# Splitting the GLA projections, their PSUM copies, the value matmuls and the key scaling into separately callable pieces on TensorE, ScalarE and VectorE

A Trainium2 kernel in raw Bass, reviewed for correctness before it was run.

## The reference

~~~python
import numpy as np
import jax
import jax.numpy as jnp
def _softmax(x, axis=-1):
    return jax.nn.softmax(x, axis=axis)
def _gelu(x):
    return jax.nn.gelu(x, approximate=True)
def _silu(x):
    return jax.nn.silu(x)
def _sigmoid(x):
    return jax.nn.sigmoid(x)
def _layernorm(x, axis=-1, eps=1e-05):
    m = jnp.mean(x, axis=axis, keepdims=True)
    v = jnp.var(x, axis=axis, keepdims=True)
    return (x - m) / jnp.sqrt(v + eps)
def _scatter_add(tgt, idx, src, axis=0):
    return tgt.at[idx].add(src)
def _segment_sum(src, seg, n):
    return jax.ops.segment_sum(src, seg, n)
kernel_name = 'mk_decoder_preln_d1_seqx_r8_8a3939'
def setup_inputs(seed: int=0):
    np.random.seed(seed)
    _w = jnp.asarray
    def _rec_inputs():
        import jax
        import jax.numpy as jnp
        _rk = jax.random.key(seed)
        x = 7.22e-05 + 1 * jax.random.normal(jax.random.fold_in(_rk, 1), (64, 64, 128), jnp.float32)
        _lenS = 64 - jax.random.randint(jax.random.fold_in(_rk, 7), (64,), 0, max(1, 64 // 4) + 1, jnp.int32)
        _lenS2 = 64 - jax.random.randint(jax.random.fold_in(_rk, 8), (64,), 0, max(1, 64 // 4) + 1, jnp.int32)
        _ctx_1024P = jax.random.normal(jax.random.fold_in(_rk, 11), (64, 16, 128), jnp.float32)
        _ctx_1024c = jax.random.dirichlet(jax.random.fold_in(_rk, 511), 0.3 * jnp.ones((16,), jnp.float32), (64, 64))
        _ctx_1024t = jnp.einsum('bsk,bkd->bsd', _ctx_1024c, _ctx_1024P)
        _ctx_1024t = _ctx_1024t * jax.lax.rsqrt(jnp.mean(jnp.square(_ctx_1024t)) + 1e-12) * 0.953939
        ctx_1024 = 4.13588e-05 + 0.999923 * (_ctx_1024t + 0.3 * jax.random.normal(jax.random.fold_in(_rk, 611), (64, 64, 128), jnp.float32))
        _validS = jnp.arange(64)[None, :] < _lenS[:, None]
        _validS2 = jnp.arange(64)[None, :] < _lenS2[:, None]
        _causal = jnp.tril(jnp.ones((64, 64), dtype=bool))
        mask_1_bf0 = jnp.logical_not(jnp.ones((1,), dtype=bool))
        return (x, ctx_1024, mask_1_bf0)
    x, ctx_1024, mask_1_bf0 = _rec_inputs()
    def _L0_attn_setup():
        import jax, jax.numpy as jnp
        import numpy as np
        NUM_HEADS = 8
        D_CONV = 4
        NORMALIZER = 16.0
        LN_EPS = 1e-05
        def _causal_dwconv_silu(x, w):
            xt = jnp.transpose(x, (0, 2, 1))
            y = jax.lax.conv_general_dilated(xt, w[:, None, :], window_strides=(1,), padding=[(w.shape[1] - 1, 0)], feature_group_count=x.shape[-1], dimension_numbers=('NCH', 'OIH', 'NCH'))
            return jnp.transpose(jax.nn.silu(y), (0, 2, 1))
        def _gla(q, k, v, gk, scale):
            B, H, L, Dk = q.shape
            Dv = v.shape[-1]
            def step(S, inp):
                qt, kt, vt, gt = inp
                S = S * jnp.exp(gt)[..., None] + kt[..., None] * vt[..., None, :]
                ot = jnp.einsum('bhk,bhkv->bhv', qt * scale, S)
                return (S, ot)
            mv = lambda a: jnp.moveaxis(a, 2, 0)
            S0 = jnp.zeros((B, H, Dk, Dv), q.dtype)
            _, o = jax.lax.scan(step, S0, (mv(q), mv(k), mv(v), mv(gk)))
            return jnp.moveaxis(o, 0, 2)
        key = jax.random.key(seed)
        ks = jax.random.split(key, 9)
        B, L, E = (4, 256, 128)
        dk = E // 2
        return {'x': jax.random.normal(ks[0], (B, L, E), jnp.float32), 'conv_w': jax.random.normal(ks[1], (E, D_CONV), jnp.float32) * 0.3, 'wq': jax.random.normal(ks[2], (E, dk), jnp.float32) * 0.02, 'wkg': jax.random.normal(ks[3], (E, dk), jnp.float32) * 0.02, 'wv': jax.random.normal(ks[4], (E, E), jnp.float32) * 0.02, 'wg': jax.random.normal(ks[5], (E, E), jnp.float32) * 0.02, 'bg': jax.random.normal(ks[6], (E,), jnp.float32) * 0.02, 'wout': jax.random.normal(ks[7], (E, E), jnp.float32) * 0.02, 'aug_balance': jax.random.normal(ks[8], (dk,), jnp.float32) * 0.1}
    _L0_attn_all = _L0_attn_setup()
    _L0_attn_in = {k: v for k, v in _L0_attn_all.items() if k in ('conv_w', 'wq', 'wkg', 'wv', 'wg', 'bg', 'wout', 'aug_balance')}
    del _L0_attn_all
    def _L0_xattn_setup():
        import jax, jax.numpy as jnp
        import numpy as np
        EMBED_DIM = 128
        N_HEAD = 16
        D_K = EMBED_DIM // N_HEAD
        key = jax.random.key(seed)
        kq, kk, kv, kwq, kwk, kwv, kwo = jax.random.split(key, 7)
        B, S, E = (4, 256, EMBED_DIM)
        scale = 1.0 / np.sqrt(E)
        return {'Q': jax.random.normal(kq, (B, S, E), dtype=jnp.float32), 'K': jax.random.normal(kk, (B, S, E), dtype=jnp.float32), 'V': jax.random.normal(kv, (B, S, E), dtype=jnp.float32), 'mask': jnp.zeros((1,), dtype=jnp.bool_), 'Wq': jax.random.normal(kwq, (E, E), dtype=jnp.float32) * scale, 'Wk': jax.random.normal(kwk, (E, E), dtype=jnp.float32) * scale, 'Wv': jax.random.normal(kwv, (E, E), dtype=jnp.float32) * scale, 'Wo': jax.random.normal(kwo, (E, E), dtype=jnp.float32) * scale}
    _L0_xattn_all = _L0_xattn_setup()
    _L0_xattn_in = {k: v for k, v in _L0_xattn_all.items() if k in ('Wq', 'Wk', 'Wv', 'Wo')}
    del _L0_xattn_all
    def _L0_ffn_setup():
        import jax, jax.numpy as jnp
        import numpy as np
        CAPACITY_RATIO = 0.75
        key = jax.random.key(seed)
        k1, k2, k3 = jax.random.split(key, 3)
        B, L, D = (4, 1024, 128)
        x = jax.random.normal(k1, (B, L, D), dtype=jnp.float32)
        w_router = jax.random.normal(k2, (D,), dtype=jnp.float32) * 0.02
        w_block = jax.random.normal(k3, (D, D), dtype=jnp.float32) * 0.02
        return {'x': x, 'w_router': w_router, 'w_block': w_block}
    _L0_ffn_all = _L0_ffn_setup()
    _L0_ffn_in = {k: v for k, v in _L0_ffn_all.items() if k in ('w_router', 'w_block')}
    del _L0_ffn_all
    return {'x': x, 'ctx_1024': ctx_1024, 'mask_1_bf0': mask_1_bf0, 'L0_attn_conv_w': _L0_attn_in['conv_w'], 'L0_attn_wq': _L0_attn_in['wq'], 'L0_attn_wkg': _L0_attn_in['wkg'], 'L0_attn_wv': _L0_attn_in['wv'], 'L0_attn_wg': _L0_attn_in['wg'], 'L0_attn_bg': _L0_attn_in['bg'], 'L0_attn_wout': _L0_attn_in['wout'], 'L0_attn_aug_balance': _L0_attn_in['aug_balance'], 'L0_xattn_Wq': _L0_xattn_in['Wq'], 'L0_xattn_Wk': _L0_xattn_in['Wk'], 'L0_xattn_Wv': _L0_xattn_in['Wv'], 'L0_xattn_Wo': _L0_xattn_in['Wo'], 'L0_ffn_w_router': _L0_ffn_in['w_router'], 'L0_ffn_w_block': _L0_ffn_in['w_block']}
def reference(x, ctx_1024, mask_1_bf0, L0_attn_conv_w, L0_attn_wq, L0_attn_wkg, L0_attn_wv, L0_attn_wg, L0_attn_bg, L0_attn_wout, L0_attn_aug_balance, L0_xattn_Wq, L0_xattn_Wk, L0_xattn_Wv, L0_xattn_Wo, L0_ffn_w_router, L0_ffn_w_block):
    import jax
    import jax.numpy as jnp
    def _L0_attn_ref(x, conv_w, wq, wkg, wv, wg, bg, wout, aug_balance):
        import jax, jax.numpy as jnp
        import numpy as np
        NUM_HEADS = 8
        D_CONV = 4
        NORMALIZER = 16.0
        LN_EPS = 1e-05
        def _causal_dwconv_silu(x, w):
            xt = jnp.transpose(x, (0, 2, 1))
            y = jax.lax.conv_general_dilated(xt, w[:, None, :], window_strides=(1,), padding=[(w.shape[1] - 1, 0)], feature_group_count=x.shape[-1], dimension_numbers=('NCH', 'OIH', 'NCH'))
            return jnp.transpose(jax.nn.silu(y), (0, 2, 1))
        def _gla(q, k, v, gk, scale):
            B, H, L, Dk = q.shape
            Dv = v.shape[-1]
            def step(S, inp):
                qt, kt, vt, gt = inp
                S = S * jnp.exp(gt)[..., None] + kt[..., None] * vt[..., None, :]
                ot = jnp.einsum('bhk,bhkv->bhv', qt * scale, S)
                return (S, ot)
            mv = lambda a: jnp.moveaxis(a, 2, 0)
            S0 = jnp.zeros((B, H, Dk, Dv), q.dtype)
            _, o = jax.lax.scan(step, S0, (mv(q), mv(k), mv(v), mv(gk)))
            return jnp.moveaxis(o, 0, 2)
        B, L, E = x.shape
        H = NUM_HEADS
        xc = _causal_dwconv_silu(x, conv_w)
        q = xc @ wq
        kg = xc @ wkg
        v = xc @ wv
        g = xc @ wg + bg
        gk = jax.nn.log_sigmoid(kg) / NORMALIZER
        k = 1.0 - jnp.exp(gk)
        dkh = q.shape[-1] // H
        to_heads = lambda t: t.reshape(B, L, H, -1).transpose(0, 2, 1, 3)
        qh, kh, vh, gkh = (to_heads(q), to_heads(k), to_heads(v), to_heads(gk))
        scale = dkh ** (-0.5)
        o = _gla(qh, kh, vh, gkh, scale)
        aug = aug_balance.reshape(H, dkh)
        aug_w = jnp.einsum('bhld,hd,bhld->bhl', qh, aug, kh)
        o = o + jax.nn.sigmoid(aug_w[..., None] * vh)
        mu = o.mean(-1, keepdims=True)
        var = o.var(-1, keepdims=True)
        o = (o - mu) * jax.lax.rsqrt(var + LN_EPS)
        o = o.transpose(0, 2, 1, 3).reshape(B, L, E)
        return jax.nn.silu(g) * o @ wout
    def _L0_xattn_ref(Q, K, V, mask, Wq, Wk, Wv, Wo):
        import jax, jax.numpy as jnp
        import numpy as np
        EMBED_DIM = 128
        N_HEAD = 16
        D_K = EMBED_DIM // N_HEAD
        B, S, E = Q.shape
        H, Dk = (N_HEAD, D_K)
        q = (Q @ Wq.T).reshape(B, S, H, Dk).transpose(0, 2, 1, 3)
        k = (K @ Wk.T).reshape(B, S, H, Dk).transpose(0, 2, 1, 3)
        v = (V @ Wv.T).reshape(B, S, H, Dk).transpose(0, 2, 1, 3)
        scores = jnp.einsum('bhqd,bhkd->bhqk', q, k) / jnp.sqrt(jnp.float32(Dk))
        attn = jax.nn.softmax(scores, axis=-1)
        ctx = jnp.einsum('bhqk,bhkd->bhqd', attn, v)
        ctx = ctx.transpose(0, 2, 1, 3).reshape(B, S, E)
        return ctx @ Wo.T
    def _L0_ffn_ref(x, w_router, w_block):
        import jax, jax.numpy as jnp
        import numpy as np
        CAPACITY_RATIO = 0.75
        B, L, D = x.shape
        k = max(1, int(L * CAPACITY_RATIO))
        scores = jnp.einsum('bld,d->bl', x, w_router)
        _, top_idx = jax.lax.top_k(scores, k)
        selected = jnp.take_along_axis(x, top_idx[:, :, None], axis=1)
        processed = jax.nn.gelu(jnp.einsum('bkd,de->bke', selected, w_block))
        batch_idx = jnp.arange(B)[:, None]
        out = x.at[batch_idx, top_idx].set(processed)
        return out
    x = x + _L0_attn_ref(_layernorm(x, axis=-1), L0_attn_conv_w, L0_attn_wq, L0_attn_wkg, L0_attn_wv, L0_attn_wg, L0_attn_bg, L0_attn_wout, L0_attn_aug_balance)
    x = x + _L0_xattn_ref(_layernorm(x, axis=-1), ctx_1024, ctx_1024, mask_1_bf0, L0_xattn_Wq, L0_xattn_Wk, L0_xattn_Wv, L0_xattn_Wo)
    x = x + _L0_ffn_ref(_layernorm(x, axis=-1), L0_ffn_w_router, L0_ffn_w_block)
    return x
_drawn_inputs = setup_inputs
def setup_inputs(seed=0):
    import zlib
    import numpy as np
    out = dict(_drawn_inputs(seed))
    spreads = {}
    factors = {'L0_attn_wkg': 8.0,
     'L0_attn_wv': 3.014,
     'L0_attn_wg': 3.005,
     'L0_attn_bg': 3.731,
     'L0_attn_wout': 3.02,
     'L0_attn_aug_balance': 8.0}
    for name, (base, spread) in spreads.items():
        noise = np.random.default_rng([zlib.crc32(name.encode()), seed]).standard_normal(out[name].shape)
        drawn = base * np.exp(spread * noise) if base else spread * noise
        out[name] = jnp.asarray(drawn.astype(out[name].dtype))
    for name, factor in factors.items():
        out[name] = (out[name] * factor).astype(out[name].dtype)
    return out
~~~

## The kernel before

This version passed the check below.

Parts that the change does not touch are left out, as marked.

~~~python
import concourse.bass as bass
from concourse import mybir
from contextlib import ExitStack
def decoder_layer(
    nc: bass.Bass,
    x: bass.AP, ctx_in: bass.AP, conv_w: bass.AP, wq: bass.AP, wkg: bass.AP, wv: bass.AP, wg: bass.AP,
    bg: bass.AP, wout: bass.AP, aug: bass.AP, WqT: bass.AP, WkT: bass.AP, WvT: bass.AP, WoT: bass.AP,
    w_router: bass.AP, w_block: bass.AP, out: bass.AP,
):
    fp32 = mybir.dt.float32
    bf16 = mybir.dt.bfloat16
    u32 = mybir.dt.uint32
    ALU = mybir.AluOpType
    ACT = mybir.ActivationFunctionType
    AX = mybir.AxisListType
    B, L, E = x.shape
    P = 128
    TPG = 4
    NT = B * L // P
    NG = NT // TPG
    GT = TPG * P
    SEQ = GT // L
    DK = wq.shape[1]
    H = 8
    DKH, DVH = DK // H, E // H
    XH = 16
    XD = E // XH
    NB = 2 * H
    KH = TPG * L
    TAPS = conv_w.shape[1]
    PADL = TAPS - 1 + L
    CH = 8
    NCH = L // CH
    REF = CH // 2 - 1
    NORMALIZER = 16.0
    LEAST_LOG = -20.0 * NORMALIZER
    EPS = 1e-5
    KEEP = max(1, int(L * 0.75))
    GELU_C, GELU_A = 0.7978845608028654, 0.044715
    PAIRS = XH // 2
    VC = XD + 1
# ... lines 42 to 45 left out
    with stack:
        def sb(name, cols, dt=fp32, parts=P):
            return stack.enter_context(nc.sbuf_tensor(name, [parts, cols], dt))
        def sem(name):
            return stack.enter_context(nc.semaphore(name))
# ... lines 51 to 129 left out
        def ps(name, cols):
            return stack.enter_context(nc.psum_tensor(name, [P, cols], fp32))
        PA0, PA1, AT = ps("PA0", 512), ps("PA1", 512), ps("AT", 1024)
        S, PT, PB = ps("S", 1024), ps("PT", 512), ps("PB", 512)
# ... lines 134 to 137 left out
        s_st1, s_mv1, s_ve1, s_rs1, s_xn1 = (sem(n) for n in ("s_st1", "s_mv1", "s_ve1", "s_rs1", "s_xn1"))
        s_xT, s_xpad, s_conv, s_th1, s_xc = (sem(n) for n in ("s_xT", "s_xpad", "s_conv", "s_th1", "s_xc"))
        s_QK, s_V, s_Gt, s_qk, s_vt = (sem(n) for n in ("s_QK", "s_V", "s_Gt", "s_qk", "s_vt"))
        s_ab, s_ex, s_ln, s_lsig, s_decay, s_key = (
            sem(n) for n in ("s_ab", "s_ex", "s_ln", "s_lsig", "s_decay", "s_key"))
        s_lclip, s_G, s_dq, s_dr, s_drc = (sem(n) for n in ("s_lclip", "s_G", "s_dq", "s_dr", "s_drc"))
        s_eq, s_ek, s_er, s_qs, s_ke, s_qkp, s_kc = (
# ... lines 145 to 169 left out
        WEIGHTS = [(wq_s, wq), (wkg_s, wkg), (wv_s, wv), (wg_s, wg), (wout_s, wout), (WqT_s, WqT),
                   (WkT_s, WkT), (WvT_s, WvT), (WoT_s, WoT), (wblk_s, w_block), (conv_s, conv_w),
                   (wr_s, w_router), (bg_s, bg), (aug_s, None)]
        W_IN = 16 * (len(WEIGHTS) + 1)
# ... lines 174 to 179 left out
        FIRST, LAST = 2, NG - 3
# ... lines 181 to 189 left out
        def _(sp):
# ... lines 191 to 201 left out
            def values_to_blocks(g):
# ... lines 203 to 205 left out
                for half in range(2):
                    for w in range(2):
                        src = vt[L * half:L * half + L, :].rearrange("p (j w f) -> p j w f", j=2, w=2)[:, :, w, :]
                        sp.dma_start(v_bdv[L * w:L * w + L, :, half, w, :], src).then_inc(s_vbd, 16)
            def keys_to_blocks(g, part):
                copied = held(g + 1)
                if not isinstance(g, int) or g > 0:
                    scored = held(TPG * g - 2 + 2 * part)
                    sp.wait_ge(s_S, scored)
                sp.wait_ge(s_kx, copied)
                cols = slice(GT // 2 * part, GT // 2 * part + GT // 2)
                for h in range(XH):
                    sp.dma_start(k_bdv[8 * h:8 * h + 8, h, cols], kx[8 * h:8 * h + 8, cols]).then_inc(s_kbd[part], 16)
            def store(g):
                ready = held(g + 1)
# ... lines 221 to 344 left out
                    route(c)
                if has(b):
                    group_norm(b)
                if has(c):
                    route2(c)
                if has(a):
                    keys(a)
                if has(c):
                    result(c)
                if has(b):
                    norm_b2(b)
                if has(a + 1):
                    norm_a(a + 1)
            steps(pool, step)
        @block.tensor
        def _(pe):
            def to_features(dst, src):
                for i in range(TPG):
                    last = nc.tensor.transpose(dst[:, P * i:P * i + P], src[:, P * i:P * i + P], ident[:, :])
                return last
            def transpose_x(g):
                pe.wait_ge(s_xn1, g + 1)
                pe.wait_ge(s_z, g)
                to_features(PA0, xn1).then_inc(s_xT, 1)
            def transpose_ctx(g):
                pe.wait_ge(c_in, 16 * (g + 1))
                pe.wait_ge(s_o, g + 1)
                to_features(PA1, c_s).then_inc(s_CT, 1)
            def context_keys(g):
                pe.wait_ge(s_cT, g + 1)
                pe.wait_ge(s_at, 2 * (g + 1))
                nc.tensor.matmul(AT1, WkT_s[:, :], cT[:, :], start=True, stop=True).then_inc(s_KX, 1)
            def context_values(g):
                pe.wait_ge(s_cT, g + 1)
                pe.wait_ge(s_exp, TPG * g)
                for b in range(SEQ):
                    for half in range(2):
                        last = nc.tensor.matmul(S[L * half:L * half + L, E * b:E * b + E], cT[:, L * b:L * b + L],
                                                WvT_s[:, :], start=True, stop=True)
                last.then_inc(s_VX, 1)
            def project(g):
                xc_h = xcT[:, :].rearrange("p (i x t) -> p i x t", i=TPG, x=2)
                pe.wait_ge(s_xc, g + 1)
                pe.wait_ge(s_xpad, g + 1)
                for n, w in enumerate((wq_s, wkg_s)):
                    for half in range(2):
                        last = nc.tensor.matmul(PA0[L * half:L * half + L, KH * n:KH * n + KH], w[:, :],
                                                xc_h[:, :, half, :], start=True, stop=True)
                last.then_inc(s_QK, 1)
                pe.wait_ge(s_cT, g)
                for i in range(TPG):
                    last = nc.tensor.matmul(PA1[:, E * i:E * i + E], xcT[:, P * i:P * i + P], wv_s[:, :],
                                            start=True, stop=True)
                last.then_inc(s_V, 1)
                pe.wait_ge(s_at, 2 * g)
                nc.tensor.matmul(AT0, wg_s[:, :], xcT[:, :], start=True, stop=True).then_inc(s_Gt, 1)
            def aug_weights(g):
                pe.wait_ge(s_qkp, g + 1)
                pe.wait_ge(s_og, g)
                for i in range(TPG):
                    for half in range(2):
                        last = nc.tensor.matmul(PA0[L * half:L * half + L, H * i:H * i + H],
                                                qkp[:, L * i:L * i + L], aug_sel[:, H * half:H * half + H],
                                                start=True, stop=True)
                last.then_inc(s_AUG, 1)
            def scores(g, j):
                pe.wait_ge(s_kc, TPG * g + 2 * j + 2)
                if j == 0:
                    pe.wait_ge(s_qbd, 16 * NB * (g + 1))
                    pe.wait_ge(s_gh, g + 1)
                    pe.wait_ge(s_kx, g)
                else:
                    pe.wait_ge(s_at, 2 * g + j)
                for c in range(NCH):
                    for w in range(2):
                        i = 2 * j + w
                        last = nc.tensor.matmul(AT[L * w:L * w + L, c * NB * CH:(c + 1) * NB * CH],
                                                kc_m[:, i, c, :],
                                                q_bdv[:, :, L * i + CH * c:L * i + CH * c + CH],
                                                start=True, stop=True)
                last.then_inc(s_AT, 1)
            def attend(g, j, heads=range(H)):
                pe.wait_ge(s_at, 2 * g + j + 1)
                if j == 0 and heads[0] == 0:
                    pe.wait_ge(s_vbd, 64 * (g + 1))
                    pe.wait_ge(s_x1, g)
                o_v = PA1[:, :].rearrange("p (j w f) -> p j w f", j=2, w=2)
                for h in heads:
                    for half in range(2):
                        n = H * half + h
                        last = nc.tensor.matmul(o_v[L * half:L * half + L, j, :, DVH * h:DVH * h + DVH],
                                                at_m[:, j, n, :], v_bdv[:, j, half, :, DVH * h:DVH * h + DVH],
                                                start=True, stop=True)
                if heads[-1] == H - 1:
                    last.then_inc(s_AV, 1)
            def transpose_o(g):
                pe.wait_ge(s_on, g + 1)
                pe.wait_ge(s_qk, upto(g + 2))
                to_features(PA0, on).then_inc(s_OT, 1)
            def gla_out(g):
                pe.wait_ge(s_og, g + 1)
                pe.wait_ge(s_vt, upto(g + 2))
                for i in range(TPG):
                    last = nc.tensor.matmul(PA1[:, E * i:E * i + E], ogT[:, P * i:P * i + P], wout_s[:, :],
                                            start=True, stop=True)
                last.then_inc(s_Y, 1)
            def queries(g):
                pe.wait_ge(s_xn2, g + 1)
                pe.wait_ge(s_cxT, g)
                to_features(PT, xn2).then_inc(s_T2, 1)
            def queries2(g):
                pe.wait_ge(s_xT2, g + 1)
                pe.wait_ge(s_x2, g)
                nc.tensor.matmul(PB[:, :], WqT_s[:, :], xT2[:, :], start=True, stop=True).then_inc(s_Q, 1)
            def x_scores(g, i):
                if i == 0:
                    pe.wait_ge(s_qT, g + 1)
                    pe.wait_ge(s_kbd[0], 16 * XH * (g + 1))
                    pe.wait_ge(s_vx, g + 1)
                else:
                    pe.wait_ge(s_exp, TPG * g + i)
                if i == TPG // 2:
                    pe.wait_ge(s_kbd[1], 16 * XH * (g + 1))
                hh = XH // 2
                for n in range(2):
                    for half in range(2):
                        b = 2 * i + half
                        last = nc.tensor.matmul(S[L * half:L * half + L, 512 * n:512 * n + 512],
                                                qT[:, L * b:L * b + L],
                                                k_bdv[:, hh * n:hh * n + hh, L * b:L * b + L], start=True, stop=False,
                                                skip_group_check=True)
                last.then_inc(s_S, 1)
            def less_max(g, i):
                pe.wait_ge(s_max, TPG * g + i + 1)
# ... lines 479 to 484 left out
            def x_attend(g, i, n):
# ... lines 486 to 488 left out
                pe.wait_ge(s_prT, 2 * (TPG * g + i) + n)
                if i == 0 and n == 0:
                    pe.wait_ge(s_rall, g)
                for p in range(hp):
# ... lines 493 to 501 left out
                        pe.wait_ge(s_yh, g)
                for p in range(hp * n, hp * n + hp):
                    for half in range(2):
                        last = nc.tensor.matmul(PB[L * half:L * half + L, 2 * VC * p:2 * VC * p + 2 * VC],
                                                prT_v[:, p, L * half:L * half + L], v_xv[:, 2 * i + half, p, :],
                                                start=True, stop=True)
                last.then_inc(s_PV, 1)
            def x_out(g):
                pe.wait_ge(s_cx, TPG * g + TPG)
                pe.wait_ge(s_prT, 2 * TPG * (g + 1))
                to_features(PT, cx).then_inc(s_CX, 1)
            def x_out2(g):
                pe.wait_ge(s_cxT, g + 1)
                for i in range(TPG):
                    last = nc.tensor.matmul(PB[:, E * i:E * i + E], cxT[:, P * i:P * i + P], WoT_s[:, :],
                                            start=True, stop=True)
                last.then_inc(s_WO, 1)
            def transpose_x2(g):
                pe.wait_ge(s_xn3, g + 1)
                pe.wait_ge(s_xT2, upto(g + 2))
                to_features(PT, xn3).then_inc(s_T3, 1)
            def ffn(g):
                pe.wait_ge(s_xT3, g + 1)
                x_h = xT3[:, :].rearrange("p (i x t) -> p i x t", i=TPG, x=2)
                for half in range(2):
                    last = nc.tensor.matmul(PT[L * half:L * half + L, 0:KH], wr_rep[:, :], x_h[:, :, half, :],
                                            start=True, stop=True)
                last.then_inc(s_RT, 1)
                pe.wait_ge(s_qT, upto(g + 2))
                for i in range(TPG):
                    last = nc.tensor.matmul(PB[:, E * i:E * i + E], xT3[:, P * i:P * i + P], wblk_s[:, :],
                                            start=True, stop=True)
                last.then_inc(s_FF, 1)
            pe.wait_ge(w_in, W_IN)
            pe.wait_ge(consts2, 10)
            pe.wait_ge(derived, 1)
            def step(n):
                a, b, c = n + 2, n + 1, n - 1
                A, B_, N, C = has(a), has(b), has(n), has(c)
                if B_:
                    attend(b, 1, range(H // 2))
                if N:
                    x_scores(n, 0)
                if B_:
                    attend(b, 1, range(H // 2, H))
                if N:
                    less_max(n, 0)
                if A:
                    transpose_x(a)
                if C:
                    transpose_x2(c)
                if N:
                    x_scores(n, 1)
                if B_:
                    transpose_ctx(b)
                if C:
                    ffn(c)
                if N:
                    less_max(n, 1)
                    x_attend(n, 0, 0)
                if B_:
                    context_keys(b)
                if N:
                    x_scores(n, 2)
                    x_attend(n, 0, 1)
                    x_values(n, 0, 0)
                    less_max(n, 2)
                    x_attend(n, 1, 0)
                    x_values(n, 0, 1)
                if A:
                    project(a)
                if N:
                    x_scores(n, 3)
                    x_attend(n, 1, 1)
                    x_values(n, 1, 0)
                    less_max(n, 3)
                    x_attend(n, 2, 0)
                    x_values(n, 1, 1)
                if B_:
                    transpose_o(b)
                if N:
                    x_attend(n, 2, 1)
                    x_values(n, 2, 0)
                if B_:
                    gla_out(b)
                    context_values(b)
                if N:
                    x_attend(n, 3, 0)
                    x_values(n, 2, 1)
                if A:
                    aug_weights(a)
                if N:
                    x_attend(n, 3, 1)
                    x_values(n, 3, 0)
                if A:
                    scores(a, 0)
                if N:
                    x_values(n, 3, 1)
                if A:
                    scores(a, 1)
                if N:
                    x_out(n)
                if A:
                    attend(a, 0)
                if N:
                    x_out2(n)
                if B_:
                    queries(b)
                    queries2(b)
            steps(pe, step)
        @block.scalar
        def _(act):
            def a_features(g):
                act.wait_ge(s_xT, g + 1)
                act.wait_ge(s_conv, TAPS * g)
                nc.scalar.copy(xpad_v[:, :, TAPS - 1:PADL], cut(PA0, SEQ, L)).then_inc(s_xpad, 1)
            def a_context(g):
                act.wait_ge(s_CT, g + 1)
                act.wait_ge(s_VX, g)
                nc.scalar.copy(cT[:, :], PA1[:, :]).then_inc(s_cT, 1)
            def a_silu(g):
                act.wait_ge(s_conv, TAPS * (g + 1))
                nc.scalar.activation(th1[:, :], y[:, :], ACT.Tanh).then_inc(s_th1, 1)
            def a_keys(g):
                act.wait_ge(s_KX, g + 1)
                act.wait_ge(s_kbd[0], 16 * XH * g)
                act.wait_ge(s_kbd[1], 16 * XH * g)
                nc.scalar.copy(kx[:, :], AT1).then_inc(s_kx, 1)
            def a_proj(g):
                act.wait_ge(s_QK, g + 1)
                act.wait_ge(s_qkp, g)
                nc.scalar.copy(qk[:, :], PA0[:, :]).then_inc(s_qk, 1)
                act.wait_ge(s_Gt, g + 1)
                act.wait_ge(s_sg, g)
                nc.scalar.activation(gh[:, :], AT0, ACT.Identity, bias=bg_half[:, :], scale=0.5).then_inc(s_gh, 1)
                act.wait_ge(s_V, g + 1)
                act.wait_ge(s_vbd, 64 * g)
                act.wait_ge(s_z, g)
                nc.scalar.copy(vt[:, :], PA1[:, :]).then_inc(s_vt, 1)
            def a_gate(g):
                act.wait_ge(s_gh, g + 1)
                nc.scalar.activation(tg[:, :], gh[:, :], ACT.Tanh).then_inc(s_tg, 1)
            def a_log(g):
                act.wait_ge(s_qk, g + 1)
                nc.scalar.activation(ab[:, :], kg_s, ACT.Abs).then_inc(s_ab, 1)
                act.wait_ge(s_ab, g + 1)
                nc.scalar.activation(ex[:, :], ab[:, :], ACT.Exp, scale=-1.0).then_inc(s_ex, 1)
                act.wait_ge(s_ex, g + 1)
                act.wait_ge(s_lsig, g)
                nc.scalar.activation(ln1p[:, :], ex[:, :], ACT.Ln, bias=1.0).then_inc(s_ln, 1)
            def a_decays(g):
                act.wait_ge(s_lsig, g + 1)
                nc.scalar.activation(decay[:, :], lsig[:, :], ACT.Exp, scale=1.0 / NORMALIZER).then_inc(s_decay, 1)
                act.wait_ge(s_dq, g + 1)
                nc.scalar.activation(e_q[:, :], dq[:, :], ACT.Exp, scale=1.0 / NORMALIZER).then_inc(s_eq, 1)
                nc.scalar.activation(e_k[:, :], dq[:, :], ACT.Exp, scale=-1.0 / NORMALIZER).then_inc(s_ek, 1)
                act.wait_ge(s_drc, g + 1)
                act.wait_ge(s_kc, TPG * g)
                nc.scalar.activation(e_r[:, :], drc[:, :], ACT.Exp, scale=1.0 / NORMALIZER).then_inc(s_er, 1)
            def a_aug(g):
                act.wait_ge(s_z, g + 1)
                act.wait_ge(s_o, g)
                nc.scalar.activation(tz[:, :], z[:, :], ACT.Tanh, scale=0.5).then_inc(s_tz, 1)
            def a_square(g):
                act.wait_ge(s_dev, g + 1)
                act.wait_ge(s_oss, g)
                nc.scalar.activation(sq1[:, :], dev[:, :], ACT.Square).then_inc(s_sq1, 1)
            def a_values(g):
                act.wait_ge(s_VX, g + 1)
                act.wait_ge(s_PV, 2 * TPG * g)
                for half in range(2):
                    rows = slice(L * half, L * half + L)
                    dst = v_x[rows, :].rearrange("p (b q u v) -> p b q u v", b=SEQ, q=PAIRS, u=2)[:, :, :, half, 0:XD]
                    src = S[rows, :].rearrange("p (b q u v) -> p b q u v", b=SEQ, q=PAIRS, u=2)[:, :, :, half, :]
                    last = nc.scalar.copy(dst, src)
                last.then_inc(s_vx, 1)
# ... lines 678 to 695 left out
                act.wait_ge(s_T3, g + 1)
                nc.scalar.copy(xT3[:, :], PT[:, :]).then_inc(s_xT3, 1)
            def b_gelu(g):
                act.wait_ge(s_FF, g + 1)
                act.wait_ge(s_gl, g)
                nc.scalar.activation(yh[:, :], PB[:, :], ACT.Copy, scale=0.5).then_inc(s_yh, 1)
                act.wait_ge(s_yh, g + 1)
                nc.scalar.activation(ysq[:, :], yh[:, :], ACT.Square).then_inc(s_ysq, 1)
            def b_gelu2(g):
                act.wait_ge(s_yv, g + 1)
                nc.scalar.activation(yt[:, :], yv[:, :], ACT.Tanh).then_inc(s_yt, 1)
            act.wait_ge(consts, 9)
            act.wait_ge(derived, 1)
            def step(n):
                a, b, c = n + 2, n + 1, n - 1
                A, B_, N, C = has(a), has(b), has(n), has(c)
                if A:
                    a_features(a)
                if N:
                    b_exp(n, 0)
                if C:
                    b_ffn(c)
                if B_:
                    a_square(b)
                if B_:
                    a_context(b)
                if N:
                    b_exp(n, 1)
                if A:
                    a_silu(a)
                if C:
                    b_gelu(c)
                if B_:
                    a_keys(b)
                if C:
                    b_gelu2(c)
                if N:
                    b_probs(n, 0)
                    b_exp(n, 2)
                if A:
                    a_proj(a)
                    a_log(a)
                if N:
                    b_probs(n, 1)
                    b_exp(n, 3)
                if A:
                    a_decays(a)
                if N:
                    b_probs(n, 2)
                if A:
                    a_gate(a)
                if N:
                    b_probs(n, 3)
                if A:
                    a_aug(a)
                if B_:
                    a_values(b)
                if N:
                    b_out(n)
                if B_:
                    b_queries(b)
                    b_queries2(b)
            steps(act, step)
        @block.vector
        def _(dve):
            def stats(g, n, src, st, mv, s_st, s_mv, s_xn):
                dve.wait_ge(s_xn, g)
                stv = cut(st, TPG, 6)
                for i in range(TPG):
                    last = nc.vector.bn_stats(stv[:, i, :], src(i))
                last.then_inc(s_st, 1)
                dve.wait_ge(s_st, g + 1)
                bear(n)
                for i in range(TPG):
                    last = nc.vector.bn_aggr(mv[:, 2 * i:2 * i + 2], stv[:, i, :])
                last.then_inc(s_mv, 1)
            def a_stats(g):
                stats(g, 0, lambda i: x_all[:, bass.ds((TPG * g + i) * E, E)], st1, mv1, s_st1, s_mv1, s_xn1)
            def norm(g, s_rs, s_read, s_xn, mv, rs, dst):
                dve.wait_ge(s_rs, g + 1)
                dve.wait_ge(s_read, g)
                for i in range(TPG):
                    last = nc.vector.tensor_scalar(dst[:, E * i:E * i + E], x_all[:, bass.ds((TPG * g + i) * E, E)],
                                                   mv[:, 2 * i:2 * i + 1], rs[:, i:i + 1],
                                                   ALU.subtract, ALU.mult)
                last.then_inc(s_xn, 1)
            def a_norm(g):
                norm(g, s_rs1, s_xT, s_xn1, mv1, rs1, xn1)
            def b_norm2(g):
                norm(g, s_rs2, s_T2, s_xn2, mv2, rs2, xn2)
            def a_conv(g):
                yv_ = cut(y, SEQ, L)
                dve.wait_ge(s_xpad, g + 1)
                nc.vector.tensor_scalar(yv_, xpad_v[:, :, 0:L], conv_half[:, 0:1], None, ALU.mult).then_inc(s_conv, 1)
                for k in range(1, TAPS):
                    dve.wait_ge(s_conv, TAPS * g + k)
                    nc.vector.scalar_tensor_tensor(out=yv_, in0=xpad_v[:, :, k:k + L], scalar=conv_half[:, k:k + 1],
                                                   in1=yv_, op0=ALU.mult, op1=ALU.add).then_inc(s_conv, 1)
            def a_silu(g):
                dve.wait_ge(s_th1, g + 1)
                dve.wait_ge(s_Gt, g)
                nc.vector.scalar_tensor_tensor(out=xcT[:, :], in0=th1[:, :], scalar=1.0, in1=y[:, :],
                                               op0=ALU.add, op1=ALU.mult).then_inc(s_xc, 1)
            def a_gate(g):
                dve.wait_ge(s_tg, g + 1)
                dve.wait_ge(s_og, g)
                nc.vector.scalar_tensor_tensor(out=sg[:, :], in0=tg[:, :], scalar=1.0, in1=gh[:, :],
                                               op0=ALU.add, op1=ALU.mult).then_inc(s_sg, 1)
            def a_decays(g):
                dve.wait_ge(s_ln, g + 1)
                dve.wait_ge(s_decay, g)
                nc.vector.scalar_tensor_tensor(out=lsig[:, :], in0=kg_s, scalar=0.0, in1=ln1p[:, :],
                                               op0=ALU.min, op1=ALU.subtract).then_inc(s_lsig, 1)
                dve.wait_ge(s_lsig, g + 1)
                nc.vector.tensor_scalar(lclip[:, :], lsig[:, :], LEAST_LOG, None, ALU.max).then_inc(s_lclip, 1)
                dve.wait_ge(s_lclip, g + 1)
                nc.vector.tensor_tensor_scan(G[:, :], carry[:, :], lclip[:, :], 0.0, ALU.mult, ALU.add).then_inc(s_G, 1)
                dve.wait_ge(s_G, g + 1)
                Gv = cut(G, TPG * NCH, CH)
                ref = cut(G, TPG, NCH, CH)[:, :, :, REF]
                dve.wait_ge(s_ek, g)
                nc.vector.tensor_tensor(cut(dq, TPG * NCH, CH), Gv,
                                        Gv[:, :, REF:REF + 1].to_broadcast([P, TPG * NCH, CH]),
                                        ALU.subtract).then_inc(s_dq, 1)
                nc.vector.tensor_tensor(cut(dr, TPG, NCH, NCH), ref.unsqueeze(3).to_broadcast([P, TPG, NCH, NCH]),
                                        ref.unsqueeze(2).to_broadcast([P, TPG, NCH, NCH]),
                                        ALU.subtract).then_inc(s_dr, 1)
                dve.wait_ge(s_dr, g + 1)
                dve.wait_ge(s_er, g)
                nc.vector.tensor_scalar(drc[:, :], dr[:, :], 0.0, None, ALU.min).then_inc(s_drc, 1)
            def a_keys(g):
                dve.wait_ge(s_decay, g + 1)
                nc.vector.tensor_scalar(key[:, :], decay[:, :], -1.0, 1.0, ALU.mult, ALU.add).then_inc(s_key, 1)
                dve.wait_ge(s_key, g + 1)
                dve.wait_ge(s_AUG, g)
                nc.vector.tensor_tensor(qkp[:, :], q_s, key[:, :], ALU.mult).then_inc(s_qkp, 1)
                dve.wait_ge(s_eq, g + 1)
                dve.wait_ge(s_qbd, 16 * NB * g)
                nc.vector.scalar_tensor_tensor(out=qs[:, :], in0=q_s, scalar=float(DKH) ** -0.5, in1=e_q[:, :],
                                               op0=ALU.mult, op1=ALU.mult).then_inc(s_qs, 1)
                dve.wait_ge(s_ek, g + 1)
                dve.wait_ge(s_kc, TPG * g)
                nc.vector.tensor_tensor(ke[:, :], key[:, :], e_k[:, :], ALU.mult).then_inc(s_ke, 1)
            def a_mask(g, j):
                dve.wait_ge(s_AT, 2 * g + j + 1)
                dve.wait_ge(s_AV, 2 * g)
                bear(3 + j)
                mask = cut(causal, NCH, CH).unsqueeze(2).to_broadcast([P, NCH, NB, CH])
                nc.vector.copy_predicated(at_c[:, j, :, :, :], mask, cut(AT, NCH, NB, CH)).then_inc(s_at, 1)
            def a_aug(g):
                dve.wait_ge(s_AUG, g + 1)
                dve.wait_ge(s_vt, g + 1)
                dve.wait_ge(s_tz, g)
                nc.vector.tensor_tensor(cut(z, TPG * H, DVH),
                                        PA0[:, 0:TPG * H].unsqueeze(2).to_broadcast([P, TPG * H, DVH]),
                                        cut(vt, TPG * H, DVH), ALU.mult).then_inc(s_z, 1)
            def a_center(g):
                dve.wait_ge(s_tz, g + 1)
                dve.wait_ge(s_AV, 2 * g + 2)
                nc.vector.scalar_tensor_tensor(out=o_s[:, :], in0=tz[:, :], scalar=0.5, in1=PA1[:, :],
                                               op0=ALU.mult, op1=ALU.add).then_inc(s_o, 1)
                dve.wait_ge(s_o, g + 1)
                nc.vector.tensor_reduce(osum[:, :], cut(o_s, TPG * H, DVH), AX.X, ALU.add).then_inc(s_osum, 1)
                dve.wait_ge(s_osum, g + 1)
                nc.vector.tensor_scalar(omean[:, :], osum[:, :], 1.0 / DVH, None, ALU.mult).then_inc(s_omean, 1)
                dve.wait_ge(s_omean, g + 1)
                dve.wait_ge(s_on, g)
                nc.vector.tensor_tensor(cut(dev, TPG * H, DVH), cut(o_s, TPG * H, DVH),
                                        omean[:, :].unsqueeze(2).to_broadcast([P, TPG * H, DVH]),
                                        ALU.subtract).then_inc(s_dev, 1)
            def a_squares(g):
                dve.wait_ge(s_sq1, g + 1)
                nc.vector.tensor_reduce(oss[:, :], cut(sq1, TPG * H, DVH), AX.X, ALU.add).then_inc(s_oss, 1)
                dve.wait_ge(s_oss, g + 1)
                dve.wait_ge(s_ors, g)
                nc.vector.tensor_scalar(ove[:, :], oss[:, :], 1.0 / DVH, EPS, ALU.mult, ALU.add).then_inc(s_ove, 1)
            def a_gated(g):
                dve.wait_ge(s_OT, g + 1)
                dve.wait_ge(s_sg, g + 1)
                dve.wait_ge(s_Y, g)
                nc.vector.tensor_tensor(ogT[:, :], PA0[:, :], sg[:, :], ALU.mult).then_inc(s_og, 1)
# ... lines 877 to 926 left out
            def b_gelu(g):
# ... lines 928 to 931 left out
                nc.vector.tensor_tensor(yv[:, :], yu[:, :], yh[:, :], ALU.mult).then_inc(s_yv, 1)
            def b_result(g, part):
                if part == 0:
                    dve.wait_ge(s_yt, g + 1)
                    nc.vector.scalar_tensor_tensor(out=gl[:, :], in0=yt[:, :], scalar=1.0, in1=yh[:, :],
# ... lines 937 to 963 left out
            nc.vector.tensor_scalar(aug_sel[:, :], block_of[:, :], aug_s[:, 0:1], None, ALU.mult)
            nc.vector.tensor_copy(wr_rep[:, :], wr_s[:, 0:1].to_broadcast([P, L])).then_inc(derived, 1)
            dve.wait_ge(derived, 1)
            dve.wait_ge(x_rest, 16)
            def step(n):
                a, b, c = n + 2, n + 1, n - 1
                A, B_, N, C = has(a), has(b), has(n), has(c)
                if N:
                    b_max(n, 0)
                if B_:
                    a_center(b)
                if A:
                    a_conv(a)
                if N:
                    b_max(n, 1)
                if C:
                    b_route(c)
                if N:
                    b_probs(n, 0)
                if B_:
                    a_squares(b)
                if A:
                    a_silu(a)
                if C:
                    b_gelu(c)
                if N:
                    b_max(n, 2)
                    b_probs(n, 1)
                    b_weigh(n, 0)
                if C:
                    b_result(c, 0)
                    b_own(c)
                if N:
                    b_max(n, 3)
                if A:
                    a_decays(a)
                if C:
                    b_taken(c)
                if A:
                    a_keys(a)
                if N:
                    b_probs(n, 2)
                    b_weigh(n, 1)
                if B_:
                    a_gated(b)
                if C:
                    b_result(c, 1)
                if B_:
                    a_residual(b)
                if N:
                    b_probs(n, 3)
                if B_:
                    b_stats2(b)
                if N:
                    b_weigh(n, 2)
                if A:
                    a_gate(a)
                    a_aug(a)
                if B_:
                    b_norm2(b)
                if A:
                    a_mask(a, 0)
                if N:
                    b_weigh(n, 3)
                if A:
                    a_mask(a, 1)
                if has(a + 1):
                    a_stats(a + 1)
                if N:
                    b_residual(n)
                if has(a + 1):
                    a_norm(a + 1)
            steps(dve, step)
_SHAPE = (64, 64, 128)
def kernel(x, ctx_1024, mask_1_bf0, L0_attn_conv_w, L0_attn_wq, L0_attn_wkg, L0_attn_wv, L0_attn_wg, L0_attn_bg,
           L0_attn_wout, L0_attn_aug_balance, L0_xattn_Wq, L0_xattn_Wk, L0_xattn_Wv, L0_xattn_Wo,
           L0_ffn_w_router, L0_ffn_w_block):
    import numpy as np
    import concourse.bacc as bacc
    from concourse.bass_utils import run_bass_kernel_spmd
    ins = {
# ... lines 1045 to 1052 left out
    for name, a in ins.items():
        a = np.ascontiguousarray(a)
        arrays[f"in_{name}"] = a
        args.append(nc.dram_tensor(f"in_{name}", a.shape, mybir.dt.from_np(a.dtype), kind="ExternalInput").ap())
    args.append(nc.dram_tensor("out_0", _SHAPE, mybir.dt.float32, kind="ExternalOutput").ap())
# ... lines 1058 to 1061 left out
~~~

## The change

The change cuts the large per-group pieces of the linear-attention stage into smaller functions, so that each can later be placed on its own in an engine's step order. `project` becomes query/key, value and gate parts, `a_proj` becomes three copies out of PSUM, `a_keys` on VectorE gives up its two scaling products, and `attend` takes a half index instead of a range of heads. Each piece states its own waits, and the write of `xcT` now names all three projections that read it. The calls stay in the order they had.

~~~diff
--- before.py
+++ after.py
@@ -381,22 +381,26 @@
                     for half in range(2):
                         last = nc.tensor.matmul(S[L * half:L * half + L, E * b:E * b + E], cT[:, L * b:L * b + L],
                                                 WvT_s[:, :], start=True, stop=True)
                 last.then_inc(s_VX, 1)
-            def project(g):
+            def project_qk(g):
                 xc_h = xcT[:, :].rearrange("p (i x t) -> p i x t", i=TPG, x=2)
                 pe.wait_ge(s_xc, g + 1)
                 pe.wait_ge(s_xpad, g + 1)
                 for n, w in enumerate((wq_s, wkg_s)):
                     for half in range(2):
                         last = nc.tensor.matmul(PA0[L * half:L * half + L, KH * n:KH * n + KH], w[:, :],
                                                 xc_h[:, :, half, :], start=True, stop=True)
                 last.then_inc(s_QK, 1)
+            def project_v(g):
+                pe.wait_ge(s_xc, g + 1)
                 pe.wait_ge(s_cT, g)
                 for i in range(TPG):
                     last = nc.tensor.matmul(PA1[:, E * i:E * i + E], xcT[:, P * i:P * i + P], wv_s[:, :],
                                             start=True, stop=True)
                 last.then_inc(s_V, 1)
+            def project_g(g):
+                pe.wait_ge(s_xc, g + 1)
                 pe.wait_ge(s_at, 2 * g)
                 nc.tensor.matmul(AT0, wg_s[:, :], xcT[:, :], start=True, stop=True).then_inc(s_Gt, 1)
             def aug_weights(g):
                 pe.wait_ge(s_qkp, g + 1)
@@ -422,11 +426,12 @@
                                                 kc_m[:, i, c, :],
                                                 q_bdv[:, :, L * i + CH * c:L * i + CH * c + CH],
                                                 start=True, stop=True)
                 last.then_inc(s_AT, 1)
-            def attend(g, j, heads=range(H)):
+            def attend(g, j, part):
+                heads = range(H // 2 * part, H // 2 * part + H // 2)
                 pe.wait_ge(s_at, 2 * g + j + 1)
-                if j == 0 and heads[0] == 0:
+                if j == 0 and part == 0:
                     pe.wait_ge(s_vbd, 64 * (g + 1))
                     pe.wait_ge(s_x1, g)
                 o_v = PA1[:, :].rearrange("p (j w f) -> p j w f", j=2, w=2)
                 for h in heads:
@@ -434,9 +439,9 @@
                         n = H * half + h
                         last = nc.tensor.matmul(o_v[L * half:L * half + L, j, :, DVH * h:DVH * h + DVH],
                                                 at_m[:, j, n, :], v_bdv[:, j, half, :, DVH * h:DVH * h + DVH],
                                                 start=True, stop=True)
-                if heads[-1] == H - 1:
+                if part == 1:
                     last.then_inc(s_AV, 1)
             def transpose_o(g):
                 pe.wait_ge(s_on, g + 1)
                 pe.wait_ge(s_qk, upto(g + 2))
@@ -538,13 +543,13 @@
             def step(n):
                 a, b, c = n + 2, n + 1, n - 1
                 A, B_, N, C = has(a), has(b), has(n), has(c)
                 if B_:
-                    attend(b, 1, range(H // 2))
+                    attend(b, 1, 0)
                 if N:
                     x_scores(n, 0)
                 if B_:
-                    attend(b, 1, range(H // 2, H))
+                    attend(b, 1, 1)
                 if N:
                     less_max(n, 0)
                 if A:
                     transpose_x(a)
@@ -568,9 +573,11 @@
                     less_max(n, 2)
                     x_attend(n, 1, 0)
                     x_values(n, 0, 1)
                 if A:
-                    project(a)
+                    project_qk(a)
+                    project_v(a)
+                    project_g(a)
                 if N:
                     x_scores(n, 3)
                     x_attend(n, 1, 1)
                     x_values(n, 1, 0)
@@ -601,9 +608,10 @@
                     scores(a, 1)
                 if N:
                     x_out(n)
                 if A:
-                    attend(a, 0)
+                    attend(a, 0, 0)
+                    attend(a, 0, 1)
                 if N:
                     x_out2(n)
                 if B_:
                     queries(b)
@@ -626,15 +634,17 @@
                 act.wait_ge(s_KX, g + 1)
                 act.wait_ge(s_kbd[0], 16 * XH * g)
                 act.wait_ge(s_kbd[1], 16 * XH * g)
                 nc.scalar.copy(kx[:, :], AT1).then_inc(s_kx, 1)
-            def a_proj(g):
+            def a_qk(g):
                 act.wait_ge(s_QK, g + 1)
                 act.wait_ge(s_qkp, g)
                 nc.scalar.copy(qk[:, :], PA0[:, :]).then_inc(s_qk, 1)
+            def a_gates(g):
                 act.wait_ge(s_Gt, g + 1)
                 act.wait_ge(s_sg, g)
                 nc.scalar.activation(gh[:, :], AT0, ACT.Identity, bias=bg_half[:, :], scale=0.5).then_inc(s_gh, 1)
+            def a_v(g):
                 act.wait_ge(s_V, g + 1)
                 act.wait_ge(s_vbd, 64 * g)
                 act.wait_ge(s_z, g)
                 nc.scalar.copy(vt[:, :], PA1[:, :]).then_inc(s_vt, 1)
@@ -732,9 +742,11 @@
                 if N:
                     b_probs(n, 0)
                     b_exp(n, 2)
                 if A:
-                    a_proj(a)
+                    a_qk(a)
+                    a_gates(a)
+                    a_v(a)
                     a_log(a)
                 if N:
                     b_probs(n, 1)
                     b_exp(n, 3)
@@ -792,9 +804,10 @@
                     nc.vector.scalar_tensor_tensor(out=yv_, in0=xpad_v[:, :, k:k + L], scalar=conv_half[:, k:k + 1],
                                                    in1=yv_, op0=ALU.mult, op1=ALU.add).then_inc(s_conv, 1)
             def a_silu(g):
                 dve.wait_ge(s_th1, g + 1)
-                dve.wait_ge(s_Gt, g)
+                for read in (s_QK, s_V, s_Gt):
+                    dve.wait_ge(read, g)
                 nc.vector.scalar_tensor_tensor(out=xcT[:, :], in0=th1[:, :], scalar=1.0, in1=y[:, :],
                                                op0=ALU.add, op1=ALU.mult).then_inc(s_xc, 1)
             def a_gate(g):
                 dve.wait_ge(s_tg, g + 1)
@@ -828,12 +841,15 @@
                 nc.vector.tensor_scalar(key[:, :], decay[:, :], -1.0, 1.0, ALU.mult, ALU.add).then_inc(s_key, 1)
                 dve.wait_ge(s_key, g + 1)
                 dve.wait_ge(s_AUG, g)
                 nc.vector.tensor_tensor(qkp[:, :], q_s, key[:, :], ALU.mult).then_inc(s_qkp, 1)
+            def a_scaled_q(g):
                 dve.wait_ge(s_eq, g + 1)
                 dve.wait_ge(s_qbd, 16 * NB * g)
                 nc.vector.scalar_tensor_tensor(out=qs[:, :], in0=q_s, scalar=float(DKH) ** -0.5, in1=e_q[:, :],
                                                op0=ALU.mult, op1=ALU.mult).then_inc(s_qs, 1)
+            def a_scaled_k(g):
+                dve.wait_ge(s_key, g + 1)
                 dve.wait_ge(s_ek, g + 1)
                 dve.wait_ge(s_kc, TPG * g)
                 nc.vector.tensor_tensor(ke[:, :], key[:, :], e_k[:, :], ALU.mult).then_inc(s_ke, 1)
             def a_mask(g, j):
@@ -1000,8 +1016,10 @@
                 if C:
                     b_taken(c)
                 if A:
                     a_keys(a)
+                    a_scaled_q(a)
+                    a_scaled_k(a)
                 if N:
                     b_probs(n, 2)
                     b_weigh(n, 1)
                 if B_:
~~~

## The check

The check is the build for the chip, then a run in the instruction-level simulator with its race detector on. The run must end, and the outputs must be finite and agree with the reference within bounds. The ways it can end:

A. it passes
B. a data race: two accesses to the same memory (SBUF, PSUM or DRAM) that nothing orders, a PSUM bank conflict among them
C. a semaphore race: a wait that different increments can meet, or an increment or clear that is not ordered with a wait and can change what the wait sees
D. deadlock or hang: instructions wait on each other for ever, whether the build finds the cycle, the simulator stops, or the run times out
E. NaN or inf turns up in an output or on the way
F. wrong values: finite, but they differ from the reference by more than the check allows
G. a read of memory that was never written or still holds another tile's data, or an access out of bounds
H. the build refuses the kernel: no space, an operand or instruction that the hardware rules do not allow, or a check of the builder such as low-precision accumulation
I. the chip stops the program with an error

## The review, before the run

**Issue order.** In the PE `step`, `project(a)` becomes `project_qk(a)`, `project_v(a)`, `project_g(a)` back to back. ScalarE runs `a_qk`, `a_gates`, `a_v`, `a_log`, which is the old body's order. VectorE runs `a_keys`, `a_scaled_q`, `a_scaled_k`, also as before. `attend(a, 0)` becomes parts 0 and 1 with nothing between them. No engine's data instructions move, and no wait or increment is dropped.

**`xcT`.** VectorE writes it in `a_silu`. It is read only by the three projections. The old guard was `s_Gt >= g`, relying on in-order PE completion for the other two reads. The new loop waits on `s_QK`, `s_V` and `s_Gt`, each at `g`. Each semaphore rises by one per group from PE alone, so value `g` means groups 0 to g-1 have been read. At g = 0 the wait is for zero and passes. Three increments of the previous group are needed where one was before, and all come from the same PE step, so no new cycle arises. The forward direction is `s_xc >= g + 1`, now repeated in each part.

**`attend` heads and `s_AV`.** With H = 8, `range(H // 2 * part, H // 2 * part + H // 2)` gives 0–3 and 4–7, so all eight heads are covered once. `if part == 1` fires exactly where `heads[-1] == H - 1` did. Each group therefore gives two increments, j = 0 and j = 1. That matches `s_AV >= 2 * g + 2` in `a_center` and `s_AV >= 2 * g` in `a_mask`. Part 0 at j = 0 still waits for `s_vbd` at 64(g+1) and `s_x1` at g before PA1 is written. Part 1 follows on the same engine. The added `s_at` wait in part 1 repeats a value already reached.

**PA0.** `project_qk` keeps `s_xc` and `s_xpad`, so the transposed x has left the bank before Q and K overwrite it. `a_qk` still waits for `s_QK`.

**PA1.** `project_v` keeps `s_cT >= g`, so the previous group's context transpose has been copied out. `a_v` still waits for `s_V`, for `s_vbd` at 64g and for `s_z` at g before overwriting `vt`.

**AT.** `project_g` keeps `s_at >= 2 * g`, meaning both masks of the previous group have read AT. `scores` at j = 0 still waits for `s_gh` before overwriting AT0, and `a_gates` keeps the signal.

**PSUM accumulation.** The PSUM page of the Trainium skill says a first matmul clears written-bits over its bank and quadrants but leaves the data. Every matmul touched here has `start=True, stop=True`, so splitting the head loop leaves no open group to lose.

**`qs`, `ke`, `key`.** `a_scaled_q` keeps `s_eq` and `s_qbd`. `a_scaled_k` keeps `s_ek` and `s_kc` and adds `s_key >= g + 1`, already met inside `a_keys`. All increments remain one per group.

**Deadlock.** Every added wait is either met earlier on the same engine or is implied by a wait already there (`s_Gt >= g` comes after `s_QK` and `s_V` on PE). The wait graph gains no cycle.

**Names and call sites.** All three step functions are visible and call only the new forms. ScalarE's `a_gates` and `a_v` do not shadow `a_gate` or `a_values`. VectorE has no earlier visible `a_scaled_q` or `a_scaled_k`.

**Build.** There are no new semaphores, buffers or banks. The waits in the dynamic loop use expressions already present on that engine (`g`, `g + 1`, `2 * g + j + 1`). Four waits before one instruction already occur in `scores`.

**Shapes and numerics.** No operand, slice or constant changed.

**Least trust.** The place that deserves it is the `a_silu` wait loop on VectorE. It is the only new cross-engine wait, and the `steps` helper that drives the dynamic trips is not shown. Its semaphores each have one producer and rise monotonically, so the suspicion closes.

A 96%, B 1%, C 0.5%, D 1%, E 0.2%, F 0.4%, G 0.2%, H 0.6%, I 0.1%.

Forecast: A

## The result

The version passed the check.

## Why

The pass is explained by the order of work not changing. In the printed `step` functions the new pieces are called one after another, where the old function was called; the two halves of `attend` for `b` stay on either side of `x_scores(n, 0)`, as before. PE issues `project_qk(a)`, `project_v(a)`, `project_g(a)`. ScalarE issues `a_qk(a)`, `a_gates(a)`, `a_v(a)` and then `a_log(a)`. VectorE issues `a_keys(a)`, `a_scaled_q(a)`, `a_scaled_k(a)`. Every old wait and increment survives, and the version before passed with that order.

**`xcT`.** VectorE writes it in `a_silu`, and the three projections read it. The new guard is `for read in (s_QK, s_V, s_Gt): dve.wait_ge(read, g)`. Each semaphore gains one per group, so the value g means that groups 0 to g-1 have been read. For group 0 the waits ask for zero. The old guard was `s_Gt` alone. The gate matmul is issued last of the three, and the Trainium skill ("TensorE: Matmul & The Clock Gate") says matmuls start and complete in program order. So `s_Gt` reaching g already implied the other two, and the extra waits can add no cycle.

A slip to `g + 1` here would have hung the kernel. In VectorE's code that wait stands before the instruction that raises `s_xc`. In PE's code `pe.wait_ge(s_xc, g + 1)` stands before the matmul that raises `s_QK`. VectorE would wait for PE and PE for VectorE (not run).

**`s_AV`.** `heads = range(H // 2 * part, H // 2 * part + H // 2)` with `H = 8` gives heads 0 to 3 and 4 to 7. `if part == 1:` raises `s_AV` once for each j, so twice per group, which meets `dve.wait_ge(s_AV, 2 * g + 2)` in `a_center`.

Had `attend(a, 0, 1)` been left out, group 0 would give one increment, from `attend(b, 1, 1)`. In PE's order that call comes before `transpose_ctx(b)`, which waits for `s_o`. `a_center` raises `s_o` only after `s_AV` reaches 2. PE would then wait for VectorE at `transpose_ctx` and VectorE for PE at `a_center` (not run).

**PA0, PA1 and AT.** The waits that protect each bank went with the matmuls that overwrite it: `s_xpad` into `project_qk`, `s_cT` into `project_v`, `s_at` into `project_g`. Each touched matmul has `start=True, stop=True`, so the cut opens no accumulation group across functions.

**`ke` and `key`.** `a_scaled_k` reads `key`, written in `a_keys`, and now waits for it itself: `dve.wait_ge(s_key, g + 1)`. That value is already reached when the function is called, so the wait costs no progress.

The evidence does not show that the added waits are needed. The version before passed without them; they could matter if pieces were reordered or moved, which no run shows. `steps`, `has`, `held` and `upto` are among the lines left out, so how the loop's trips are emitted is taken from the earlier pass.

## On a chip

The pass does not measure time, so whether the added waits cost anything on a chip is open; nothing shown settles it. The results of `Exp`, `Ln` and `Tanh` on a chip come from table fits with per-function error budgets, as the Trainium skill ("ScalarE: Activation LUTs") states, and nothing shown says how closely the simulator follows those tables.

## The review in hindsight

The forecast was right. The deciding step was "No engine's data instructions move, and no wait or increment is dropped", followed by a check that each added wait is already met on its engine or implied by `s_Gt`. The counts of `s_AV` and of the heads closed the one place where control flow really changed form.

One sentence is loose. The review calls the `a_silu` loop "the only new cross-engine wait", but `pe.wait_ge(s_xc, g + 1)` is also new in `project_v` and `project_g`, and it waits for VectorE. The review had covered those as repeats under `xcT`, so the conclusion stands. What sets the `a_silu` loop apart is that its two added waits name semaphores that VectorE did not visibly wait on at that place before.

## What to carry to other kernels

When a function is cut into pieces without moving them, compare the sequence of instructions, waits and increments on each engine before and after; before taking over the old ordering argument, check that nothing is dropped or reordered and that each added wait is already met on its engine or implied by a wait that stays. Give each piece the waits for what it reads and overwrites, and make the next writer of a shared operand wait for every piece that reads it. Where an increment hangs on a condition such as the last half, count the increments per group against each wait on that semaphore.
